# A change to a kernel

A Trainium2 kernel in Tile for eight cores. Each change is traced through the code before it is run; then its result is given, and at the end why.

## The inputs

From the reference program:

~~~python
kernel_name = 'mk_prb_d1_jaxref_r8_b2efb3'
~~~

The reference program's inputs, by name, type and shape, before any split over the cores:

~~~text
L0_attn_x: bfloat16 [8, 1024, 128]
L0_attn_ln_w: bfloat16 [128]
L0_attn_ln_b: bfloat16 [128]
L0_attn_W_in: bfloat16 [772, 128]
L0_attn_conv_w: bfloat16 [512, 4]
L0_attn_conv_b: bfloat16 [512]
L0_attn_dt_bias: bfloat16 [4]
L0_attn_A_log: bfloat16 [4]
L0_attn_D: bfloat16 [4]
L0_attn_rms_w: bfloat16 [256]
L0_attn_W_out: bfloat16 [128, 256]
L0_ffn_kernel_router_DE: bfloat16 [128, 8]
L0_ffn_kernel_gating_EDF: bfloat16 [8, 128, 256]
L0_ffn_kernel_up_EDF: bfloat16 [8, 128, 256]
L0_ffn_kernel_down_EFD: bfloat16 [8, 256, 128]
~~~

## The kernel

This version passes the check below.

~~~python
import concourse.bass as bass
from concourse import mybir
from concourse.replica_groups import (
    PhysicalAddress,
    get_dma_mask_from_physical,
    logical_to_physical_core_id,
)
F32 = mybir.dt.float32
BF16 = mybir.dt.bfloat16
ACT = mybir.ActivationFunctionType
ALU = mybir.AluOpType
AX = mybir.AxisListType
P = 128
NT = 8
H = 4
EPS = 1e-5
GROUPS = [list(range(8))]
def input_shard_spec():
    return {"L0_attn_x": (("core_a", "core_b", "hbm"), None, None)}
def kernel(tc, ins, outs):
    nc = tc.nc
    pe, dve, act, pool, sp = nc.tensor, nc.vector, nc.scalar, nc.gpsimd, nc.sync
    x_d = ins["L0_attn_x"]
    out_d = outs[0]
    with (
        tc.sbuf_pool(name="const", bufs=1) as cst,
        tc.sbuf_pool(name="work", bufs=3) as wk,
        tc.psum_pool(name="fp", bufs=4) as fpp,
        tc.psum_pool(name="sp", bufs=2) as spp,
        tc.psum_pool(name="acc", bufs=2) as accp,
    ):
        pid = sp.partition_id()
        def psf(shape, dt=F32, name="psf"):
            return fpp.tile(shape, dt, name=name, tag="psf")
        def pss(shape, dt=F32, name="pss"):
            return spp.tile(shape, dt, name=name, tag="pss")
        act.preload_act_table_set("natural_log_exp_and_others")
        x_t = cst.tile([P, NT, P], BF16, name="x_t")
        xv = x_d[0].rearrange("(q p j) d -> p q (j d)", p=P, j=2)
        for hf in range(2):
            sp.dma_start(out=x_t[:, 4 * hf : 4 * hf + 4, :].rearrange("p (q j) d -> p q (j d)", j=2),
                         in_=xv[:, 2 * hf : 2 * hf + 2, :])
        wxbc = cst.tile([P, 4, P], BF16, name="wxbc")
        sp.dma_start(out=wxbc[:], in_=ins["L0_attn_W_in"][256:768, :].rearrange("(c b) d -> c b d", b=4))
        cw = cst.tile([P, 4, 4], BF16, name="cw")
        act.dma_start(out=cw[:], in_=ins["L0_attn_conv_w"].rearrange("(c b) k -> c b k", b=4))
        wzr = cst.tile([P, 2, P], BF16, name="wzr")
        act.dma_start(out=wzr[:], in_=ins["L0_attn_W_in"][0:256, :].rearrange("(c b) d -> c b d", b=2))
        wdt = cst.tile([H, P], BF16, name="wdt")
        act.dma_start(out=wdt[:], in_=ins["L0_attn_W_in"][768:772, :])
        hv = cst.tile([P, 3, H], BF16, name="hv")
        hvk = ("L0_attn_dt_bias", "L0_attn_A_log", "L0_attn_D")
        lnw = cst.tile([P, 2], BF16, name="lnw")
        wr = cst.tile([P, 8], BF16, name="wr")
        sp.dma_start(out=wr[:], in_=ins["L0_ffn_kernel_router_DE"][:, :])
        act.dma_start(out=lnw[:, 0:1], in_=ins["L0_attn_ln_w"][:, None])
        sp.dma_start(out=lnw[:, 1:2], in_=ins["L0_attn_ln_b"][:, None])
        act.dma_start(out=hv[:, 0, :], in_=ins[hvk[0]][None, :].to_broadcast([P, H]))
        sp.dma_start(out=hv[:, 1, :], in_=ins[hvk[1]][None, :].to_broadcast([P, H]))
        wg = cst.tile([P, 8, 256], BF16, name="wg")
        wu = cst.tile([P, 8, 256], BF16, name="wu")
        wd = cst.tile([P, 8, 2, P], BF16, name="wd")
        ones_f = cst.tile([P, P], F32, name="ones_f")
        pool.memset(ones_f[:], 1.0)
        def tri(dt, op, sgn, name):
            t = cst.tile([P, P], dt, name=name)
            pool.affine_select(out=t[:], in_=ones_f[:], compare_op=op, fill=0.0, base=0,
                               pattern=[[sgn, P]], channel_multiplier=-sgn)
            return t
        ident = tri(BF16, ALU.is_equal, 1, "ident")
        sc = []
        for k in range(4):
            s_ = cst.tile([P, 4, P], BF16, name=f"sc{k}")
            pool.tensor_tensor(s_[:], wxbc[:], cw[:, :, k : k + 1].to_broadcast([P, 4, P]), op=ALU.mult)
            sc.append(s_)
        ones_b = cst.tile([P, P], BF16, name="ones_b")
        pool.memset(ones_b[:], 1.0)
        gt_b = tri(BF16, ALU.is_gt, -1, "gt_b")
        le_b = tri(BF16, ALU.is_ge, 1, "le_b")
        le_f = tri(F32, ALU.is_ge, 1, "le_f")
        gt_f = tri(F32, ALU.is_gt, -1, "gt_f")
        pool.dma_start(out=hv[:, 2, :], in_=ins[hvk[2]][None, :].to_broadcast([P, H]))
        cbias = cst.tile([P, 2], BF16, name="cbias")
        pool.dma_start(out=cbias[:], in_=ins["L0_attn_conv_b"][256:512].rearrange("(b c) -> c b", c=P))
        cbrow = cst.tile([1, 256], BF16, name="cbrow")
        pool.dma_start(out=cbrow[:], in_=ins["L0_attn_conv_b"][None, 0:256])
        rw = cst.tile([P, 2], BF16, name="rw")
        pool.dma_start(out=rw[:], in_=ins["L0_attn_rms_w"].rearrange("(b c) -> c b", c=P))
        wo = cst.tile([P, 256], BF16, name="wo")
        pool.dma_start(out=wo[:], in_=ins["L0_attn_W_out"][:, :])
        mhalf = cst.tile([P, 2], F32, name="mhalf")
        pool.memset(mhalf[:], -0.5)
        sp.dma_start(out=wg[:], in_=ins["L0_ffn_kernel_gating_EDF"].rearrange("e d f -> d e f"))
        sp.dma_start(out=wu[:], in_=ins["L0_ffn_kernel_up_EDF"].rearrange("e d f -> d e f"))
        sp.dma_start(out=wd[:], in_=ins["L0_ffn_kernel_down_EFD"].rearrange("e (f b) d -> f e b d", b=2))
        st = cst.tile([P, NT, 6], F32, name="st")
        mv = cst.tile([P, NT, 2], F32, name="mv")
        vv = cst.tile([P, 2, NT], F32, name="vv")
        rs12 = cst.tile([P, 2, NT], F32, name="rs12")
        nb = cst.tile([P, NT], F32, name="nb")
        xn = cst.tile([P, NT, P], BF16, name="xn")
        hs = cst.tile([P, NT, P], BF16, name="hs")
        rs1, rs2 = rs12[:, 0, :], rs12[:, 1, :]
        for hf in range(2):
            s4 = slice(4 * hf, 4 * hf + 4)
            for t in range(4 * hf, 4 * hf + 4):
                dve.bn_stats(out=st[:, t, :], in_=x_t[:, t, :])
            for t in range(4 * hf, 4 * hf + 4):
                dve.bn_aggr(out=mv[:, t, :], in_=st[:, t, :])
            dve.tensor_scalar(vv[:, 0, s4], mv[:, s4, 1], EPS, None, op0=ALU.add)
            dve.tensor_scalar(vv[:, 1, s4], mv[:, s4, 1], 1.0 + EPS, EPS * EPS, op0=ALU.mult, op1=ALU.add)
            act.activation(vv[:, :, s4], vv[:, :, s4], ACT.Ln)
            act.activation(rs12[:, :, s4], vv[:, :, s4], ACT.Exp, scale=-0.5)
        xT = cst.tile([P, NT * P], BF16, name="xT")
        px = psf([P, NT, P], BF16)
        for t in range(NT):
            pe.transpose(px[:, t, :], x_t[:, t, :], ident[:])
        act.copy(xT[:], px[:].rearrange("p a b -> p (a b)"))
        lnwf = cst.tile([P, 2], F32, name="lnwf")
        dve.tensor_copy(lnwf[:], lnw[:])
        hvf = cst.tile([P, 3, H], F32, name="hvf")
        dve.tensor_copy(hvf[:, 0:2], hv[:, 0:2])
        negA = cst.tile([P, H], F32, name="negA")
        act.activation(negA[:], hvf[:, 1, :], ACT.Exp)
        act.preload_act_table_set("softplus")
        hT = cst.tile([P, 3 + NT * P], BF16, name="hT")
        dve.memset(hT[:, 0:3], 0.0)
        xnT = cst.tile([P, NT * P], BF16, name="xnT")
        for hf in range(2):
            s4 = slice(4 * hf, 4 * hf + 4)
            ph = pss([P, 4, P], BF16)
            for t in range(4 * hf, 4 * hf + 4):
                dve.tensor_scalar(hs[:, t, :], x_t[:, t, :], mv[:, t, 0:1], rs2[:, t : t + 1],
                                  op0=ALU.subtract, op1=ALU.mult)
                pe.transpose(ph[:, t - 4 * hf, :], hs[:, t, :], ident[:])
            for q in range(2):
                o = 3 + 512 * hf + 256 * q
                dve.tensor_scalar(hT[:, o : o + 256].rearrange("p (a j) -> p j a", j=2),
                                  ph[:, 2 * q : 2 * q + 2, :], lnwf[:, 0:1], lnwf[:, 1:2],
                                  op0=ALU.mult, op1=ALU.add)
        dve.scalar_tensor_tensor(nb[:], mv[:, :, 0], -1.0, rs1, op0=ALU.mult, op1=ALU.mult)
        wdtT = cst.tile([P, H], BF16, name="wdtT")
        pdt = pss([P, H], BF16)
        pe.transpose(pdt[:, :], wdt[:], ident[0:H, 0:H])
        act.copy(wdtT[:], pdt[:, :])
        wkT = cst.tile([P, 4, 512], BF16, name="wkT")
        for k in range(4):
            pw = psf([P, 4, P], BF16)
            for b in range(4):
                pe.transpose(pw[:, b, :], sc[k][:, b, :], ident[:])
            act.copy(wkT[:, k, :].rearrange("p (c b) -> p b c", b=4), pw[:])
        wz = cst.tile([P, 256], BF16, name="wz")
        pz = pss([P, 2, P], BF16)
        for b in range(2):
            pe.transpose(pz[:, b, :], wzr[:, b, :], ident[:])
        act.copy(wz[:].rearrange("p (c b) -> p b c", b=2), pz[:])
        pd = pss([P, NT, H])
        for t in range(NT):
            pe.matmul(pd[:, t, :], lhsT=hT[:, 3 + t * P : 3 + (t + 1) * P], rhs=wdtT[:], start=True, stop=True)
        dtr = cst.tile([P, NT, H], F32, name="dtr")
        dve.tensor_tensor(dtr[:], pd[:], hvf[:, None, 0, :].to_broadcast([P, NT, H]), op=ALU.add)
        dts = cst.tile([P, NT, H], F32, name="dts")
        act.activation(dts[:], dtr[:], ACT.Softplus)
        act.preload_act_table_set("exp_and_others")
        a = cst.tile([P, NT, H], F32, name="a")
        dve.scalar_tensor_tensor(a[:], dts[:], -1.0, negA[:, None, :].to_broadcast([P, NT, H]),
                                 op0=ALU.mult, op1=ALU.mult)
        a_b = cst.tile([P, NT, H], BF16, name="a_b")
        dve.tensor_copy(a_b[:], a[:])
        af = a[:].rearrange("p c h -> p (c h)")
        pc = pss([P, 3, NT * H])
        pe.matmul(pc[:, 0, :], lhsT=le_f[:], rhs=af, start=True, stop=True)
        pe.matmul(pc[:, 1, :], lhsT=gt_f[:], rhs=af, start=True, stop=True)
        pe.matmul(pc[:, 2, :], lhsT=ones_f[:], rhs=af, start=True, stop=True)
        ea = cst.tile([P, 3, NT, H], F32, name="ea")
        act.activation(ea[:].rearrange("p k c h -> p (k c h)"), pc[:].rearrange("p k f -> p (k f)"), ACT.Exp)
        E_t = cst.tile([P, NT, H, P], BF16, name="E_t")
        for c in range(NT):
            R = wk.tile([P, H, P], BF16, name="R")
            if c % 3 == 2:
                pool.affine_select(out=R[:], in_=a[:, c, :, None].to_broadcast([P, H, P]), compare_op=ALU.is_ge,
                                   fill=0.0, base=0, pattern=[[0, H], [1, P]], channel_multiplier=-1)
            else:
                dve.tensor_tensor(R[:], le_b[:, None, :].to_broadcast([P, H, P]),
                                  a_b[:, c, :, None].to_broadcast([P, H, P]), op=ALU.mult)
            pD = pss([P, H * P])
            pe.matmul(pD[:], lhsT=gt_b[:], rhs=R[:].rearrange("p h l -> p (h l)"), start=True, stop=True)
            act.activation(E_t[:, c, :, :].rearrange("p h l -> p (h l)"), pD[:], ACT.Exp)
        pn = psf([P, NT, P], BF16)
        for t in range(NT):
            act.activation(xn[:, t, :], x_t[:, t, :], ACT.Identity, bias=nb[:, t : t + 1], scale=rs1[:, t : t + 1])
            pe.transpose(pn[:, t, :], xn[:, t, :], ident[:])
        act.copy(xnT[:], pn[:].rearrange("p a b -> p (a b)"))
        pr = psf([P, 9, 8])
        for t in range(NT):
            pe.matmul(pr[:, t, :], lhsT=xT[:, t * P : (t + 1) * P], rhs=wr[:], start=True, stop=True)
        pe.matmul(pr[:, 8, :], lhsT=ones_b[:], rhs=wr[:], start=True, stop=True)
        cs = cst.tile([P, 8], F32, name="cs")
        dve.tensor_copy(cs[:], pr[:, 8, :])
        lg = cst.tile([P, NT, 8], F32, name="lg")
        mcs = cst.tile([P, NT, 8], F32, name="mcs")
        dve.tensor_tensor(mcs[:], mv[:, :, 0:1].to_broadcast([P, NT, 8]),
                          cs[:, None, :].to_broadcast([P, NT, 8]), op=ALU.mult)
        dve.tensor_tensor(lg[:], pr[:, 0:8, :], mcs[:], op=ALU.subtract)
        dve.tensor_tensor(lg[:], lg[:], rs12[:, 0, :, None].to_broadcast([P, NT, 8]), op=ALU.mult)
        red = cst.tile([P, NT], F32, name="red")
        dve.reduce_max(red[:], lg[:], axis=AX.X)
        dve.tensor_tensor(lg[:], lg[:], red[:, :, None].to_broadcast([P, NT, 8]), op=ALU.subtract)
        pb = cst.tile([P, NT, 8], F32, name="pb")
        act.activation(pb[:], lg[:], ACT.Exp)
        sm = cst.tile([P, NT], F32, name="sm")
        dve.reduce_sum(sm[:], pb[:], axis=AX.X)
        dve.reciprocal(sm[:], sm[:])
        dve.tensor_tensor(pb[:], pb[:], sm[:, :, None].to_broadcast([P, NT, 8]), op=ALU.mult)
        m8 = cst.tile([P, NT, 8], F32, name="m8")
        for t in range(NT):
            dve.max(out=m8[:, t, :], in_=pb[:, t, :])
        mm = cst.tile([P, NT, 8], F32, name="mm")
        pool.memset(mm[:], -5.0)
        dve.tensor_copy(mm[:, :, 0:2], m8[:, :, 0:2])
        left = cst.tile([P, NT, 8], F32, name="left")
        for t in range(NT):
            dve.match_replace(out=left[:, t, :], in_to_replace=mm[:, t, :], in_values=pb[:, t, :], imm_value=-1.0)
        ew = cst.tile([P, NT, 8], F32, name="ew")
        dve.tensor_tensor(ew[:], pb[:], m8[:, :, 0:1].to_broadcast([P, NT, 8]), op=ALU.subtract)
        act.activation(ew[:], ew[:], ACT.Exp)
        dve.scalar_tensor_tensor(ew[:], left[:], -1.0, ew[:], op0=ALU.is_equal, op1=ALU.mult)
        dve.reduce_sum(sm[:], ew[:], axis=AX.X)
        dve.reciprocal(sm[:], sm[:])
        w_b = cst.tile([P, 8, NT], BF16, name="w_b")
        dve.tensor_tensor(w_b[:].rearrange("p e t -> p t e"), ew[:],
                          sm[:, :, None].to_broadcast([P, NT, 8]), op=ALU.mult)
        pwt = psf([64, P], BF16)
        pe.transpose(pwt[:], w_b[:].rearrange("p e t -> p (e t)"), ident[:])
        wT = cst.tile([64, P], BF16, name="wT")
        dve.tensor_copy(wT[:], pwt[:])
        w_dram = nc.dram_tensor("w_scratch", [64, P], BF16)
        sp.dma_start(out=w_dram[:, :], in_=wT[:])
        wb = cst.tile([P, 8, NT * P], BF16, name="wb")
        for hf in range(2):
            src = w_dram[:, :].rearrange("(e t) p -> e (t p)", e=8)[:, hf * 512 : (hf + 1) * 512]
            sp.dma_start(out=wb[:, :, hf * 512 : (hf + 1) * 512], in_=src[None, :, :].to_broadcast([P, 8, 512]))
        cbf = cst.tile([P, 2], F32, name="cbf")
        pool.tensor_copy(cbf[:], cbias[:])
        rwf = cst.tile([P, 2], F32, name="rwf")
        pool.tensor_copy(rwf[:], rw[:])
        pool.tensor_copy(hvf[:, 2], hv[:, 2])
        DI = cst.tile([P, H, P], BF16, name="DI")
        pool.tensor_tensor(DI[:], ident[:, None, :].to_broadcast([P, H, P]),
                           hvf[:, 2, :, None].to_broadcast([P, H, P]), op=ALU.mult)
        dd = cst.tile([P, NT, H], F32, name="dd")
        pool.tensor_tensor(dd[:], dts[:], ea[:, 1], op=ALU.mult)
        woT = cst.tile([P, 2, P], BF16, name="woT")
        def prep_wo():
            pwo = pss([P, 2, P], BF16)
            for b in range(2):
                pe.transpose(pwo[:, b, :], wo[:, b * P : (b + 1) * P], ident[:])
            for b in range(2):
                act.mul(woT[:, b, :], pwo[:, b, :], rwf[:, b : b + 1])
        bcT = cst.tile([P, 2, NT * P], BF16, name="bcT")
        X = cst.tile([P, NT, 256], BF16, name="X")
        sz = cst.tile([P, NT, 256], BF16, name="sz")
        Bt = cst.tile([P, NT, P], BF16, name="Bt")
        Gm = cst.tile([P, NT, P], BF16, name="Gm")
        Xdt = cst.tile([P, NT, H, 64], BF16, name="Xdt")
        Xdec = cst.tile([P, NT, H, 64], BF16, name="Xdec")
        def proj_bc(hf, b):
            pb_ = psf([P, 512])
            for k in range(4):
                pe.matmul(pb_[:], lhsT=wkT[:, k, 256 + b * P : 256 + (b + 1) * P],
                          rhs=hT[:, hf * 512 + k : hf * 512 + k + 512], start=(k == 0), stop=(k == 3))
            act.activation(bcT[:, b, hf * 512 : (hf + 1) * 512], pb_[:], ACT.Silu, bias=cbf[:, b : b + 1])
        def proj_x(t2):
            px2 = psf([P, 2, 256])
            for j in range(2):
                t = 2 * t2 + j
                for k in range(4):
                    pe.matmul(px2[:, j, :], lhsT=hT[:, t * P + k : t * P + k + P], rhs=wkT[:, k, 0:256],
                              start=(j == 0 and k == 0), stop=False, skip_group_check=True)
                pe.matmul(px2[:, j, :], lhsT=ones_b[0:1, :], rhs=cbrow[:], start=False, stop=True,
                          skip_group_check=True)
            act.activation(X[:, 2 * t2 : 2 * t2 + 2, :].rearrange("p a b -> p (a b)"),
                           px2[:].rearrange("p a b -> p (a b)"), ACT.Silu)
            for c in (2 * t2, 2 * t2 + 1):
                xc = X[:, c, :].rearrange("p (h q) -> p h q", h=H)
                pool.tensor_tensor(Xdt[:, c], xc, dts[:, c, :, None].to_broadcast([P, H, 64]), op=ALU.mult)
                if c < NT - 1:
                    pool.tensor_tensor(Xdec[:, c], xc, dd[:, c, :, None].to_broadcast([P, H, 64]), op=ALU.mult)
        def proj_z(t2):
            pz2 = psf([P, 2, 256])
            for j in range(2):
                t = 2 * t2 + j
                pe.matmul(pz2[:, j, :], lhsT=hT[:, 3 + t * P : 3 + t * P + P], rhs=wz[:], start=True, stop=True)
            act.activation(sz[:, 2 * t2 : 2 * t2 + 2, :].rearrange("p a b -> p (a b)"),
                           pz2[:].rearrange("p a b -> p (a b)"), ACT.Silu)
        def prep_g(hf):
            s4 = slice(4 * hf, 4 * hf + 4)
            pbt = pss([P, 4, P], BF16)
            for j in range(4):
                c = 4 * hf + j
                pe.transpose(pbt[:, j, :], bcT[:, 0, c * P : (c + 1) * P], ident[:])
            dve.tensor_copy(Bt[:, s4, :], pbt[:])
            pg = pss([P, 4, P])
            for j in range(4):
                c = 4 * hf + j
                pe.matmul(pg[:, j, :], lhsT=bcT[:, 0, c * P : (c + 1) * P], rhs=bcT[:, 1, c * P : (c + 1) * P],
                          start=True, stop=True)
            dve.tensor_tensor(Gm[:, s4, :], pg[:], le_b[:, None, :].to_broadcast([P, 4, P]), op=ALU.mult)
        S = cst.tile([P, H, 64], F32, name="S")
        Sb = cst.tile([P, NT, 256], BF16, name="Sb")
        y = cst.tile([P, NT, 256], BF16, name="y")
        yn = cst.tile([P, NT, 256], BF16, name="yn")
        ss = cst.tile([P, NT], F32, name="ss")
        rsy = cst.tile([P, NT], F32, name="rsy")
        ynT = cst.tile([P, 2, NT * P], BF16, name="ynT")
        def scan(c):
            M = wk.tile([P, H, P], BF16, name="M")
            dve.tensor_tensor(M[:], E_t[:, c], Gm[:, c, None, :].to_broadcast([P, H, P]), op=ALU.mult)
            pY = pss([P, 2, H, 64])
            if c > 0:
                pe.matmul(pY[:, 1].rearrange("p h q -> p (h q)"), lhsT=bcT[:, 1, c * P : (c + 1) * P],
                          rhs=Sb[:, c, :], start=True, stop=True, skip_group_check=True)
                yo = wk.tile([P, H, 64], BF16, name="yo")
                dve.tensor_tensor(yo[:], pY[:, 1], ea[:, 0, c, :, None].to_broadcast([P, H, 64]), op=ALU.mult)
            for h in range(H):
                pe.matmul(pY[:, 0, h, :], lhsT=DI[:, h, :], rhs=X[:, c, h * 64 : (h + 1) * 64],
                          start=(c == 0 and h == 0), stop=False, skip_group_check=True)
            for h in range(H):
                pe.matmul(pY[:, 0, h, :], lhsT=M[:, h, :], rhs=Xdt[:, c, h, :],
                          start=False, stop=(c == 0), skip_group_check=True)
            if c > 0:
                pe.matmul(pY[:, 0].rearrange("p h q -> p (h q)"), lhsT=ident[:],
                          rhs=yo[:].rearrange("p h q -> p (h q)"), start=False, stop=True, skip_group_check=True)
            if c < NT - 1:
                pS = pss([P, H, 64])
                pe.matmul(pS[:].rearrange("p h q -> p (h q)"), lhsT=Bt[:, c, :],
                          rhs=Xdec[:, c].rearrange("p h q -> p (h q)"), start=True, stop=True)
                if c == 0:
                    dve.tensor_copy(S[:], pS[:])
                else:
                    pool.tensor_tensor(S[:], S[:], ea[:, 2, c, :, None].to_broadcast([P, H, 64]), op=ALU.mult)
                    dve.tensor_tensor(S[:], S[:], pS[:], op=ALU.add)
                pool.tensor_copy(Sb[:, c + 1, :], S[:].rearrange("p h q -> p (h q)"))
            dve.tensor_tensor(y[:, c, :], pY[:, 0].rearrange("p h q -> p (h q)"), sz[:, c, :], op=ALU.mult)
            sq = wk.tile([P, 256], BF16, name="sq")
            act.activation(sq[:], y[:, c, :], ACT.Square, accum_out=ss[:, c : c + 1])
        def norm_y(q):
            s2 = slice(2 * q, 2 * q + 2)
            dve.tensor_scalar(rsy[:, s2], ss[:, s2], 1.0 / 256.0, EPS, op0=ALU.mult, op1=ALU.add)
            pool.tensor_tensor(rsy[:, s2], rsy[:, s2], mhalf[:], op=ALU.pow)
            py = pss([P, 2, 2, P], BF16)
            for c in (2 * q, 2 * q + 1):
                act.mul(yn[:, c, :], y[:, c, :], rsy[:, c : c + 1])
                for b in range(2):
                    pe.transpose(py[:, b, c - 2 * q, :], yn[:, c, b * P : (b + 1) * P], ident[:])
            dve.tensor_copy(ynT[:, :, q * 256 : (q + 1) * 256].rearrange("p b (a l) -> p b a l", a=2), py[:])
        accs = {}
        def ffn(q, e):
            sl = slice(q * 256, (q + 1) * 256)
            pool.tensor_tensor(wb[:, e, sl], wb[:, e, sl], xnT[:, sl], op=ALU.mult)
            pg = psf([P, 2, 256])
            pu = psf([P, 2, 256])
            for f in range(2):
                pe.matmul(pg[:, f, :], lhsT=wg[:, e, f::2], rhs=xnT[:, sl], start=True, stop=True)
            for f in range(2):
                pe.matmul(pu[:, f, :], lhsT=wu[:, e, f::2], rhs=wb[:, e, sl], start=True, stop=True)
            sg = wk.tile([P, 2, 256], BF16, name="sg")
            act.activation(sg[:].rearrange("p a b -> p (a b)"), pg[:].rearrange("p a b -> p (a b)"), ACT.Silu)
            hh = wk.tile([P, 2, 256], BF16, name="hh")
            dve.tensor_tensor(hh[:], sg[:], pu[:], op=ALU.mult)
            if e == 0:
                accs[q] = accp.tile([P, 4, P], F32, name="acc")
                for j in range(2):
                    for src in (xT, xnT):
                        pe.matmul(accs[q][:, j, :], lhsT=src[:, q * 256 + j * P : q * 256 + (j + 1) * P],
                                  rhs=ident[:], start=(j == 0 and src is xT), stop=False, skip_group_check=True)
            for f in range(2):
                for j in range(2):
                    pe.matmul(accs[q][:, j, :], lhsT=hh[:, f, j * P : (j + 1) * P], rhs=wd[:, e, f, :],
                              start=False, stop=False, skip_group_check=True)
        finA = cst.tile([P, 3, 256], BF16, name="finA")
        finB = cst.tile([P, 1, 256], BF16, name="finB")
        def finish(q):
            for j in range(2):
                for b in range(2):
                    pe.matmul(accs[q][:, j, :], lhsT=ynT[:, b, q * 256 + j : (q + 1) * 256 : 2], rhs=woT[:, b, :],
                              start=False, stop=(b == 1), skip_group_check=True)
            dst = finA[:, q, :] if q < 3 else finB[:, 0, :]
            act.copy(dst, accs[q][:, 0:2, :].rearrange("p a b -> p (a b)"))
        for hf in range(2):
            for b in range(2):
                proj_bc(hf, b)
            prep_g(hf)
            for t2 in (2 * hf, 2 * hf + 1):
                proj_x(t2)
                proj_z(t2)
        prep_wo()
        units = [(q, e) for q in range(4) for e in range(8)]
        u = 0
        for c in range(NT):
            scan(c)
            for _ in range(2):
                ffn(*units[u])
                u += 1
            if c % 2 == 1:
                norm_y(c // 2)
        finish(0)
        everyA = cst.tile([P, 8, 3, 256], BF16, name="everyA")
        everyB = cst.tile([P, 8, 1, 256], BF16, name="everyB")
        ov = out_d.rearrange("r (q p j) d -> p r q (j d)", p=P, j=2)
        for _ in range(8):
            ffn(*units[u])
            u += 1
        finish(1)
        finish(2)
        for _ in range(2):
            ffn(*units[u])
            u += 1
        with tc.collective(replica_groups=GROUPS, shared_outs=[everyA[:], everyB[:]], sems=2) as cc:
            def send(i, fin, every):
                for arm in tc.SwitchCoreId([mybir.EngineType.Pool], n=128):
                    me = arm.logical % 8
                    base = arm.logical - me
                    def phys(rank):
                        return logical_to_physical_core_id(base + rank, arm.node_id_4, trn_type="TRN2")
                    root = phys(0)
                    masks = {q: get_dma_mask_from_physical(phys(q), root) for q in range(1, 8)}
                    if me == 0:
                        if i == 0:
                            cc.wait_entry_barrier(synchronizes=[everyA[:], everyB[:]])
                        cc.wait_inc(cc.sems[i], sum(m.bit_count() for m in masks.values()), acquire=[every[:]])
                    else:
                        pa = PhysicalAddress.from_phys(root, node_id=arm.node_id_4)
                        cc.remote_dma(every[:, me].rearrange("p a b -> p (a b)"),
                                      fin[:].rearrange("p a b -> p (a b)"),
                                      remote_sem=cc.sems[i], pid=pa.pnc, routing_id=pa.rid,
                                      dma_engine_mask=masks[me])
            send(0, finA, everyA)
            for _ in range(6):
                ffn(*units[u])
                u += 1
            finish(3)
            with tc.If(pid == 0):
                sp.dma_start(out=ov[:, 0, 0:3, :], in_=finA[:])
                for q in range(1, 8):
                    sp.dma_start(out=ov[:, q, 0:3, :], in_=everyA[:, q])
            send(1, finB, everyB)
            with tc.If(pid == 0):
                sp.dma_start(out=ov[:, 0, 3, :], in_=finB[:, 0])
                sp.dma_start(out=ov[:, 1:8, 3, :], in_=everyB[:, 1:8, 0])
~~~

## The check

Each version is built for the chip and then run in the instruction-level simulator with its race detector on. The run must end, and the outputs must be finite and agree with the reference within bounds. A version can fail by a data race, a semaphore race, a deadlock, NaN or inf, wrong values, a read of memory that it has not written, or a refusal by the build. The simulator fills memory that was never written with NaN and refuses most reads of bytes that still belong to an earlier tile. Tile gives a tile its slot at its first write; tiles of one tag take their slots in the order in which the code first writes them, while other ready work may be reordered; a deadlock over slots is found when the kernel is built.

## Change 1, to the kernel above

~~~diff
--- before.py
+++ after.py
@@ -45,18 +45,15 @@
         cw = cst.tile([P, 4, 4], BF16, name="cw")
         act.dma_start(out=cw[:], in_=ins["L0_attn_conv_w"].rearrange("(c b) k -> c b k", b=4))
         wzr = cst.tile([P, 2, P], BF16, name="wzr")
-        act.dma_start(out=wzr[:], in_=ins["L0_attn_W_in"][0:256, :].rearrange("(c b) d -> c b d", b=2))
         wdt = cst.tile([H, P], BF16, name="wdt")
+        wr = cst.tile([P, 8], BF16, name="wr")
+        act.dma_start(out=wr[:], in_=ins["L0_ffn_kernel_router_DE"][:, :])
         act.dma_start(out=wdt[:], in_=ins["L0_attn_W_in"][768:772, :])
+        sp.dma_start(out=wzr[:], in_=ins["L0_attn_W_in"][0:256, :].rearrange("(c b) d -> c b d", b=2))
+        lnw = cst.tile([P, 2], BF16, name="lnw")
+        sp.dma_start(out=lnw[:, 0:1], in_=ins["L0_attn_ln_w"][:, None])
         hv = cst.tile([P, 3, H], BF16, name="hv")
         hvk = ("L0_attn_dt_bias", "L0_attn_A_log", "L0_attn_D")
-        lnw = cst.tile([P, 2], BF16, name="lnw")
-        wr = cst.tile([P, 8], BF16, name="wr")
-        sp.dma_start(out=wr[:], in_=ins["L0_ffn_kernel_router_DE"][:, :])
-        act.dma_start(out=lnw[:, 0:1], in_=ins["L0_attn_ln_w"][:, None])
-        sp.dma_start(out=lnw[:, 1:2], in_=ins["L0_attn_ln_b"][:, None])
-        act.dma_start(out=hv[:, 0, :], in_=ins[hvk[0]][None, :].to_broadcast([P, H]))
-        sp.dma_start(out=hv[:, 1, :], in_=ins[hvk[1]][None, :].to_broadcast([P, H]))
         wg = cst.tile([P, 8, 256], BF16, name="wg")
         wu = cst.tile([P, 8, 256], BF16, name="wu")
         wd = cst.tile([P, 8, 2, P], BF16, name="wd")
@@ -68,28 +65,26 @@
                                pattern=[[sgn, P]], channel_multiplier=-sgn)
             return t
         ident = tri(BF16, ALU.is_equal, 1, "ident")
+        pool.dma_start(out=hv[:, 1, :], in_=ins[hvk[1]][None, :].to_broadcast([P, H]))
+        pool.dma_start(out=lnw[:, 1:2], in_=ins["L0_attn_ln_b"][:, None])
+        pool.dma_start(out=hv[:, 0, :], in_=ins[hvk[0]][None, :].to_broadcast([P, H]))
         sc = []
         for k in range(4):
             s_ = cst.tile([P, 4, P], BF16, name=f"sc{k}")
-            pool.tensor_tensor(s_[:], wxbc[:], cw[:, :, k : k + 1].to_broadcast([P, 4, P]), op=ALU.mult)
             sc.append(s_)
+        cwf = cst.tile([P, 4, 4], F32, name="cwf")
+        for k in range(1, 4):
+            pool.tensor_tensor(sc[k][:], wxbc[:], cw[:, :, k : k + 1].to_broadcast([P, 4, P]), op=ALU.mult)
         ones_b = cst.tile([P, P], BF16, name="ones_b")
         pool.memset(ones_b[:], 1.0)
         gt_b = tri(BF16, ALU.is_gt, -1, "gt_b")
         le_b = tri(BF16, ALU.is_ge, 1, "le_b")
         le_f = tri(F32, ALU.is_ge, 1, "le_f")
         gt_f = tri(F32, ALU.is_gt, -1, "gt_f")
-        pool.dma_start(out=hv[:, 2, :], in_=ins[hvk[2]][None, :].to_broadcast([P, H]))
-        cbias = cst.tile([P, 2], BF16, name="cbias")
-        pool.dma_start(out=cbias[:], in_=ins["L0_attn_conv_b"][256:512].rearrange("(b c) -> c b", c=P))
-        cbrow = cst.tile([1, 256], BF16, name="cbrow")
-        pool.dma_start(out=cbrow[:], in_=ins["L0_attn_conv_b"][None, 0:256])
-        rw = cst.tile([P, 2], BF16, name="rw")
-        pool.dma_start(out=rw[:], in_=ins["L0_attn_rms_w"].rearrange("(b c) -> c b", c=P))
-        wo = cst.tile([P, 256], BF16, name="wo")
-        pool.dma_start(out=wo[:], in_=ins["L0_attn_W_out"][:, :])
         mhalf = cst.tile([P, 2], F32, name="mhalf")
         pool.memset(mhalf[:], -0.5)
+        mm = cst.tile([P, NT, 8], F32, name="mm")
+        pool.memset(mm[:], -5.0)
         sp.dma_start(out=wg[:], in_=ins["L0_ffn_kernel_gating_EDF"].rearrange("e d f -> d e f"))
         sp.dma_start(out=wu[:], in_=ins["L0_ffn_kernel_up_EDF"].rearrange("e d f -> d e f"))
         sp.dma_start(out=wd[:], in_=ins["L0_ffn_kernel_down_EFD"].rearrange("e (f b) d -> f e b d", b=2))
@@ -97,101 +92,75 @@
         mv = cst.tile([P, NT, 2], F32, name="mv")
         vv = cst.tile([P, 2, NT], F32, name="vv")
         rs12 = cst.tile([P, 2, NT], F32, name="rs12")
-        nb = cst.tile([P, NT], F32, name="nb")
         xn = cst.tile([P, NT, P], BF16, name="xn")
         hs = cst.tile([P, NT, P], BF16, name="hs")
         rs1, rs2 = rs12[:, 0, :], rs12[:, 1, :]
+        xT = cst.tile([P, NT * P], BF16, name="xT")
+        lnwf = cst.tile([P, 2], F32, name="lnwf")
+        hvf = cst.tile([P, 3, H], F32, name="hvf")
+        negA = cst.tile([P, H], F32, name="negA")
+        hT = cst.tile([P, 3 + NT * P], BF16, name="hT")
+        xnT = cst.tile([P, NT * P], BF16, name="xnT")
+        wkT = cst.tile([P, 4, 512], BF16, name="wkT")
+        wdtT = cst.tile([P, H], BF16, name="wdtT")
+        wz = cst.tile([P, 256], BF16, name="wz")
+        dve.memset(hT[:, 0:3], 0.0)
+        early = tc.manual_schedule(engines={mybir.EngineType.Activation, mybir.EngineType.DVE})
+        early.__enter__()
         for hf in range(2):
             s4 = slice(4 * hf, 4 * hf + 4)
+            px = psf([P, 4, P], BF16)
             for t in range(4 * hf, 4 * hf + 4):
                 dve.bn_stats(out=st[:, t, :], in_=x_t[:, t, :])
+                pe.transpose(px[:, t - 4 * hf, :], x_t[:, t, :], ident[:])
             for t in range(4 * hf, 4 * hf + 4):
                 dve.bn_aggr(out=mv[:, t, :], in_=st[:, t, :])
             dve.tensor_scalar(vv[:, 0, s4], mv[:, s4, 1], EPS, None, op0=ALU.add)
             dve.tensor_scalar(vv[:, 1, s4], mv[:, s4, 1], 1.0 + EPS, EPS * EPS, op0=ALU.mult, op1=ALU.add)
+            act.copy(xT[:, hf * 512 : (hf + 1) * 512], px[:].rearrange("p a b -> p (a b)"))
             act.activation(vv[:, :, s4], vv[:, :, s4], ACT.Ln)
             act.activation(rs12[:, :, s4], vv[:, :, s4], ACT.Exp, scale=-0.5)
-        xT = cst.tile([P, NT * P], BF16, name="xT")
-        px = psf([P, NT, P], BF16)
-        for t in range(NT):
-            pe.transpose(px[:, t, :], x_t[:, t, :], ident[:])
-        act.copy(xT[:], px[:].rearrange("p a b -> p (a b)"))
-        lnwf = cst.tile([P, 2], F32, name="lnwf")
+        dve.tensor_copy(cwf[:], cw[:])
+        dve.tensor_copy(hvf[:, 0:2], hv[:, 0:2])
         dve.tensor_copy(lnwf[:], lnw[:])
-        hvf = cst.tile([P, 3, H], F32, name="hvf")
-        dve.tensor_copy(hvf[:, 0:2], hv[:, 0:2])
-        negA = cst.tile([P, H], F32, name="negA")
+        for b in range(4):
+            dve.tensor_scalar_mul(sc[0][:, b, :], wxbc[:, b, :], cwf[:, b, 0:1])
         act.activation(negA[:], hvf[:, 1, :], ACT.Exp)
         act.preload_act_table_set("softplus")
-        hT = cst.tile([P, 3 + NT * P], BF16, name="hT")
-        dve.memset(hT[:, 0:3], 0.0)
-        xnT = cst.tile([P, NT * P], BF16, name="xnT")
-        for hf in range(2):
-            s4 = slice(4 * hf, 4 * hf + 4)
+        pdt = pss([P, H], BF16)
+        pe.transpose(pdt[:, :], wdt[:], ident[0:H, 0:H])
+        act.copy(wdtT[:], pdt[:, :])
+        pz = pss([P, 2, P], BF16)
+        for b in range(2):
+            pe.transpose(pz[:, b, :], wzr[:, b, :], ident[:])
+        act.copy(wz[:].rearrange("p (c b) -> p b c", b=2), pz[:])
+        def wk_fold(k):
+            pw = psf([P, 4, P], BF16)
+            for b in range(4):
+                pe.transpose(pw[:, b, :], sc[k][:, b, :], ident[:])
+            act.copy(wkT[:, k, :].rearrange("p (c b) -> p b c", b=4), pw[:])
+        wk_fold(0)
+        for hf in range(2):
             ph = pss([P, 4, P], BF16)
             for t in range(4 * hf, 4 * hf + 4):
                 dve.tensor_scalar(hs[:, t, :], x_t[:, t, :], mv[:, t, 0:1], rs2[:, t : t + 1],
                                   op0=ALU.subtract, op1=ALU.mult)
                 pe.transpose(ph[:, t - 4 * hf, :], hs[:, t, :], ident[:])
-            for q in range(2):
-                o = 3 + 512 * hf + 256 * q
-                dve.tensor_scalar(hT[:, o : o + 256].rearrange("p (a j) -> p j a", j=2),
-                                  ph[:, 2 * q : 2 * q + 2, :], lnwf[:, 0:1], lnwf[:, 1:2],
-                                  op0=ALU.mult, op1=ALU.add)
-        dve.scalar_tensor_tensor(nb[:], mv[:, :, 0], -1.0, rs1, op0=ALU.mult, op1=ALU.mult)
-        wdtT = cst.tile([P, H], BF16, name="wdtT")
-        pdt = pss([P, H], BF16)
-        pe.transpose(pdt[:, :], wdt[:], ident[0:H, 0:H])
-        act.copy(wdtT[:], pdt[:, :])
-        wkT = cst.tile([P, 4, 512], BF16, name="wkT")
-        for k in range(4):
-            pw = psf([P, 4, P], BF16)
-            for b in range(4):
-                pe.transpose(pw[:, b, :], sc[k][:, b, :], ident[:])
-            act.copy(wkT[:, k, :].rearrange("p (c b) -> p b c", b=4), pw[:])
-        wz = cst.tile([P, 256], BF16, name="wz")
-        pz = pss([P, 2, P], BF16)
-        for b in range(2):
-            pe.transpose(pz[:, b, :], wzr[:, b, :], ident[:])
-        act.copy(wz[:].rearrange("p (c b) -> p b c", b=2), pz[:])
+            if hf == 1:
+                for q in range(2):
+                    o = 3 + 256 * q
+                    dve.tensor_scalar(hT[:, o : o + 256].rearrange("p (a j) -> p j a", j=2),
+                                      ph0[:, 2 * q : 2 * q + 2, :], lnwf[:, 0:1], lnwf[:, 1:2],
+                                      op0=ALU.mult, op1=ALU.add)
+            ph0 = ph
+        wk_fold(1)
+        for q in range(2):
+            act.activation(hT[:, 515 + 256 * q : 515 + 256 * (q + 1)].rearrange("p (a j) -> p j a", j=2),
+                           ph0[:, 2 * q : 2 * q + 2, :], ACT.Identity, bias=lnwf[:, 1:2], scale=lnwf[:, 0:1])
         pd = pss([P, NT, H])
         for t in range(NT):
             pe.matmul(pd[:, t, :], lhsT=hT[:, 3 + t * P : 3 + (t + 1) * P], rhs=wdtT[:], start=True, stop=True)
-        dtr = cst.tile([P, NT, H], F32, name="dtr")
-        dve.tensor_tensor(dtr[:], pd[:], hvf[:, None, 0, :].to_broadcast([P, NT, H]), op=ALU.add)
-        dts = cst.tile([P, NT, H], F32, name="dts")
-        act.activation(dts[:], dtr[:], ACT.Softplus)
-        act.preload_act_table_set("exp_and_others")
-        a = cst.tile([P, NT, H], F32, name="a")
-        dve.scalar_tensor_tensor(a[:], dts[:], -1.0, negA[:, None, :].to_broadcast([P, NT, H]),
-                                 op0=ALU.mult, op1=ALU.mult)
-        a_b = cst.tile([P, NT, H], BF16, name="a_b")
-        dve.tensor_copy(a_b[:], a[:])
-        af = a[:].rearrange("p c h -> p (c h)")
-        pc = pss([P, 3, NT * H])
-        pe.matmul(pc[:, 0, :], lhsT=le_f[:], rhs=af, start=True, stop=True)
-        pe.matmul(pc[:, 1, :], lhsT=gt_f[:], rhs=af, start=True, stop=True)
-        pe.matmul(pc[:, 2, :], lhsT=ones_f[:], rhs=af, start=True, stop=True)
-        ea = cst.tile([P, 3, NT, H], F32, name="ea")
-        act.activation(ea[:].rearrange("p k c h -> p (k c h)"), pc[:].rearrange("p k f -> p (k f)"), ACT.Exp)
-        E_t = cst.tile([P, NT, H, P], BF16, name="E_t")
-        for c in range(NT):
-            R = wk.tile([P, H, P], BF16, name="R")
-            if c % 3 == 2:
-                pool.affine_select(out=R[:], in_=a[:, c, :, None].to_broadcast([P, H, P]), compare_op=ALU.is_ge,
-                                   fill=0.0, base=0, pattern=[[0, H], [1, P]], channel_multiplier=-1)
-            else:
-                dve.tensor_tensor(R[:], le_b[:, None, :].to_broadcast([P, H, P]),
-                                  a_b[:, c, :, None].to_broadcast([P, H, P]), op=ALU.mult)
-            pD = pss([P, H * P])
-            pe.matmul(pD[:], lhsT=gt_b[:], rhs=R[:].rearrange("p h l -> p (h l)"), start=True, stop=True)
-            act.activation(E_t[:, c, :, :].rearrange("p h l -> p (h l)"), pD[:], ACT.Exp)
-        pn = psf([P, NT, P], BF16)
-        for t in range(NT):
-            act.activation(xn[:, t, :], x_t[:, t, :], ACT.Identity, bias=nb[:, t : t + 1], scale=rs1[:, t : t + 1])
-            pe.transpose(pn[:, t, :], xn[:, t, :], ident[:])
-        act.copy(xnT[:], pn[:].rearrange("p a b -> p (a b)"))
-        pr = psf([P, 9, 8])
+        pr = pss([P, 9, 8])
         for t in range(NT):
             pe.matmul(pr[:, t, :], lhsT=xT[:, t * P : (t + 1) * P], rhs=wr[:], start=True, stop=True)
         pe.matmul(pr[:, 8, :], lhsT=ones_b[:], rhs=wr[:], start=True, stop=True)
@@ -206,24 +175,60 @@
         red = cst.tile([P, NT], F32, name="red")
         dve.reduce_max(red[:], lg[:], axis=AX.X)
         dve.tensor_tensor(lg[:], lg[:], red[:, :, None].to_broadcast([P, NT, 8]), op=ALU.subtract)
+        dtr = cst.tile([P, NT, H], F32, name="dtr")
+        dve.tensor_tensor(dtr[:], pd[:], hvf[:, None, 0, :].to_broadcast([P, NT, H]), op=ALU.add)
+        dts = cst.tile([P, NT, H], F32, name="dts")
+        act.activation(dts[:], dtr[:], ACT.Softplus)
+        act.preload_act_table_set("exp_and_others")
+        a = cst.tile([P, NT, H], F32, name="a")
+        dve.scalar_tensor_tensor(a[:], dts[:], -1.0, negA[:, None, :].to_broadcast([P, NT, H]),
+                                 op0=ALU.mult, op1=ALU.mult)
+        a_b = cst.tile([P, NT, H], BF16, name="a_b")
+        dve.tensor_copy(a_b[:], a[:])
+        Rs = []
+        for c in range(NT):
+            R = cst.tile([P, H, P], BF16, name=f"R{c}")
+            Rs.append(R)
+        for c in (0, 2, 4, 5, 7):
+            pool.affine_select(out=Rs[c][:], in_=a[:, c, :, None].to_broadcast([P, H, P]), compare_op=ALU.is_ge,
+                               fill=0.0, base=0, pattern=[[0, H], [1, P]], channel_multiplier=-1)
+        for c in (1, 3):
+            dve.tensor_tensor(Rs[c][:], le_b[:, None, :].to_broadcast([P, H, P]),
+                              a_b[:, c, :, None].to_broadcast([P, H, P]), op=ALU.mult)
+        af = a[:].rearrange("p c h -> p (c h)")
+        pc = pss([P, 3, NT * H])
+        pe.matmul(pc[:, 0, :], lhsT=le_f[:], rhs=af, start=True, stop=True)
+        pe.matmul(pc[:, 1, :], lhsT=gt_f[:], rhs=af, start=True, stop=True)
+        pe.matmul(pc[:, 2, :], lhsT=ones_f[:], rhs=af, start=True, stop=True)
+        ea = cst.tile([P, 3, NT, H], F32, name="ea")
+        E_t = cst.tile([P, NT, H, P], BF16, name="E_t")
         pb = cst.tile([P, NT, 8], F32, name="pb")
+        sm = cst.tile([P, NT], F32, name="sm")
+        m8 = cst.tile([P, NT, 8], F32, name="m8")
+        left = cst.tile([P, NT, 8], F32, name="left")
+        ew = cst.tile([P, NT, 8], F32, name="ew")
         act.activation(pb[:], lg[:], ACT.Exp)
-        sm = cst.tile([P, NT], F32, name="sm")
+        act.activation(ea[:].rearrange("p k c h -> p (k c h)"), pc[:].rearrange("p k f -> p (k f)"), ACT.Exp)
         dve.reduce_sum(sm[:], pb[:], axis=AX.X)
         dve.reciprocal(sm[:], sm[:])
         dve.tensor_tensor(pb[:], pb[:], sm[:, :, None].to_broadcast([P, NT, 8]), op=ALU.mult)
-        m8 = cst.tile([P, NT, 8], F32, name="m8")
         for t in range(NT):
             dve.max(out=m8[:, t, :], in_=pb[:, t, :])
-        mm = cst.tile([P, NT, 8], F32, name="mm")
-        pool.memset(mm[:], -5.0)
+        dve.tensor_tensor(ew[:], pb[:], m8[:, :, 0:1].to_broadcast([P, NT, 8]), op=ALU.subtract)
         dve.tensor_copy(mm[:, :, 0:2], m8[:, :, 0:2])
-        left = cst.tile([P, NT, 8], F32, name="left")
         for t in range(NT):
             dve.match_replace(out=left[:, t, :], in_to_replace=mm[:, t, :], in_values=pb[:, t, :], imm_value=-1.0)
-        ew = cst.tile([P, NT, 8], F32, name="ew")
-        dve.tensor_tensor(ew[:], pb[:], m8[:, :, 0:1].to_broadcast([P, NT, 8]), op=ALU.subtract)
-        act.activation(ew[:], ew[:], ACT.Exp)
+        dve.tensor_tensor(Rs[6][:], le_b[:, None, :].to_broadcast([P, H, P]),
+                          a_b[:, 6, :, None].to_broadcast([P, H, P]), op=ALU.mult)
+        for c in range(NT):
+            pD = (psf if c % 2 else pss)([P, H * P])
+            pe.matmul(pD[:], lhsT=gt_b[:], rhs=Rs[c][:].rearrange("p h l -> p (h l)"), start=True, stop=True)
+            act.activation(E_t[:, c, :, :].rearrange("p h l -> p (h l)"), pD[:], ACT.Exp)
+            if c == 3:
+                act.activation(ew[:], ew[:], ACT.Exp)
+            if c in (4, 5):
+                wk_fold(c - 2)
+        act.preload_act_table_set("silu_and_others")
         dve.scalar_tensor_tensor(ew[:], left[:], -1.0, ew[:], op0=ALU.is_equal, op1=ALU.mult)
         dve.reduce_sum(sm[:], ew[:], axis=AX.X)
         dve.reciprocal(sm[:], sm[:])
@@ -240,6 +245,23 @@
         for hf in range(2):
             src = w_dram[:, :].rearrange("(e t) p -> e (t p)", e=8)[:, hf * 512 : (hf + 1) * 512]
             sp.dma_start(out=wb[:, :, hf * 512 : (hf + 1) * 512], in_=src[None, :, :].to_broadcast([P, 8, 512]))
+        for hf in range(2):
+            pn = psf([P, 4, P], BF16)
+            for t in range(4 * hf, 4 * hf + 4):
+                dve.tensor_scalar(xn[:, t, :], x_t[:, t, :], mv[:, t, 0:1], rs1[:, t : t + 1],
+                                  op0=ALU.subtract, op1=ALU.mult)
+                pe.transpose(pn[:, t - 4 * hf, :], xn[:, t, :], ident[:])
+            dve.tensor_copy(xnT[:, hf * 512 : (hf + 1) * 512], pn[:].rearrange("p a b -> p (a b)"))
+        early.__exit__(None, None, None)
+        cbias = cst.tile([P, 2], BF16, name="cbias")
+        pool.dma_start(out=cbias[:], in_=ins["L0_attn_conv_b"][256:512].rearrange("(b c) -> c b", c=P))
+        cbrow = cst.tile([1, 256], BF16, name="cbrow")
+        pool.dma_start(out=cbrow[:], in_=ins["L0_attn_conv_b"][None, 0:256])
+        pool.dma_start(out=hv[:, 2, :], in_=ins[hvk[2]][None, :].to_broadcast([P, H]))
+        wo = cst.tile([P, 256], BF16, name="wo")
+        pool.dma_start(out=wo[:], in_=ins["L0_attn_W_out"][:, :])
+        rw = cst.tile([P, 2], BF16, name="rw")
+        pool.dma_start(out=rw[:], in_=ins["L0_attn_rms_w"].rearrange("(b c) -> c b", c=P))
         cbf = cst.tile([P, 2], F32, name="cbf")
         pool.tensor_copy(cbf[:], cbias[:])
         rwf = cst.tile([P, 2], F32, name="rwf")
@@ -306,7 +328,6 @@
                 pe.matmul(pg[:, j, :], lhsT=bcT[:, 0, c * P : (c + 1) * P], rhs=bcT[:, 1, c * P : (c + 1) * P],
                           start=True, stop=True)
             dve.tensor_tensor(Gm[:, s4, :], pg[:], le_b[:, None, :].to_broadcast([P, 4, P]), op=ALU.mult)
-        S = cst.tile([P, H, 64], F32, name="S")
         Sb = cst.tile([P, NT, 256], BF16, name="Sb")
         y = cst.tile([P, NT, 256], BF16, name="y")
         yn = cst.tile([P, NT, 256], BF16, name="yn")
@@ -332,15 +353,15 @@
                 pe.matmul(pY[:, 0].rearrange("p h q -> p (h q)"), lhsT=ident[:],
                           rhs=yo[:].rearrange("p h q -> p (h q)"), start=False, stop=True, skip_group_check=True)
             if c < NT - 1:
-                pS = pss([P, H, 64])
-                pe.matmul(pS[:].rearrange("p h q -> p (h q)"), lhsT=Bt[:, c, :],
-                          rhs=Xdec[:, c].rearrange("p h q -> p (h q)"), start=True, stop=True)
-                if c == 0:
-                    dve.tensor_copy(S[:], pS[:])
-                else:
-                    pool.tensor_tensor(S[:], S[:], ea[:, 2, c, :, None].to_broadcast([P, H, 64]), op=ALU.mult)
-                    dve.tensor_tensor(S[:], S[:], pS[:], op=ALU.add)
-                pool.tensor_copy(Sb[:, c + 1, :], S[:].rearrange("p h q -> p (h q)"))
+                pS = pss([P, 256])
+                pe.matmul(pS[:], lhsT=Bt[:, c, :], rhs=Xdec[:, c].rearrange("p h q -> p (h q)"),
+                          start=True, stop=(c == 0))
+                if c > 0:
+                    Sd = wk.tile([P, H, 64], BF16, name="Sd")
+                    pool.tensor_tensor(Sd[:], Sb[:, c, :].rearrange("p (h q) -> p h q", h=H),
+                                       ea[:, 2, c, :, None].to_broadcast([P, H, 64]), op=ALU.mult)
+                    pe.matmul(pS[:], lhsT=ident[:], rhs=Sd[:].rearrange("p h q -> p (h q)"), start=False, stop=True)
+                act.copy(Sb[:, c + 1, :], pS[:])
             dve.tensor_tensor(y[:, c, :], pY[:, 0].rearrange("p h q -> p (h q)"), sz[:, c, :], op=ALU.mult)
             sq = wk.tile([P, 256], BF16, name="sq")
             act.activation(sq[:], y[:, c, :], ACT.Square, accum_out=ss[:, c : c + 1])
@@ -350,14 +371,17 @@
             pool.tensor_tensor(rsy[:, s2], rsy[:, s2], mhalf[:], op=ALU.pow)
             py = pss([P, 2, 2, P], BF16)
             for c in (2 * q, 2 * q + 1):
-                act.mul(yn[:, c, :], y[:, c, :], rsy[:, c : c + 1])
+                dve.tensor_scalar_mul(yn[:, c, :], y[:, c, :], rsy[:, c : c + 1])
                 for b in range(2):
                     pe.transpose(py[:, b, c - 2 * q, :], yn[:, c, b * P : (b + 1) * P], ident[:])
             dve.tensor_copy(ynT[:, :, q * 256 : (q + 1) * 256].rearrange("p b (a l) -> p b a l", a=2), py[:])
         accs = {}
         def ffn(q, e):
             sl = slice(q * 256, (q + 1) * 256)
-            pool.tensor_tensor(wb[:, e, sl], wb[:, e, sl], xnT[:, sl], op=ALU.mult)
+            if q < 2:
+                dve.tensor_tensor(wb[:, e, sl], wb[:, e, sl], xnT[:, sl], op=ALU.mult)
+            else:
+                pool.tensor_tensor(wb[:, e, sl], wb[:, e, sl], xnT[:, sl], op=ALU.mult)
             pg = psf([P, 2, 256])
             pu = psf([P, 2, 256])
             for f in range(2):
~~~

### Trace

1. Hunks in order.
 - Loads: `wr` to the act queue, `wzr` to sp, and `hv[:,0/1]` and `lnw[:,1:2]` to pool. `cwf` is new. `sc[0]` leaves pool. The `cbias`, `cbrow`, `rw`, `wo`, `hv[:,2]` loads move later, and `mm` moves earlier.
 - Prologue: a `manual_schedule` over Activation and DVE. `px` is split in two, `pr` moves from tag psf to pss, `nb` is removed, and half of `hT` goes to act.
 - Softmax and `E_t`: eight constant tiles `R0..R7`, `pD` alternating pss and psf, `wk_fold(2)` and `(3)` inside the loop, and a silu preload.
 - `xn` on dve, with `pn` in halves.
 - Scan: `S` is dropped, `pS` becomes [P,256], `Sd` is new, act writes `Sb`.
 - `norm_y` scales `yn` on dve; `ffn` scales `wb` on dve for q<2.

2. Does each moved name have a writer before its first read? `hvk` is set before the pool DMA that uses it. `cw` arrives on the act queue, then `dve.tensor_copy(cwf[:], cw[:])`, then `cwf[:, b, 0:1]`. Both halves of `lnw` are loaded before `lnwf`. `mm` gets its memset before its dve copy of columns 0:2. `cbias`, `cbrow`, `rw`, `wo` and `hv[:,2]` are loaded after `early.__exit__`, ahead of `cbf`, `rwf`, `hvf[:, 2]`, and the later calls of `proj_x` and `prep_wo`. `nb` and `S` have no remaining reader. No gap exists here.

3. Is `sc[0]` the same product? Formerly, element (c,b,d) was wxbc times cw[c,b,0]. Now the loop takes `wxbc[:, b, :]` times `cwf[:, b, 0:1]`, a [P,1] scalar in fp32. This is the same value, with k=1..3 still on pool, so all four tiles are written.

4. Does `ph0` read the right tile? At hf=0 the `if` is skipped and `ph0 = ph` stores tile 0. At hf=1 the dve code reads `ph0`, still tile 0, into columns 3..515. Then `ph0` becomes tile 1, and act writes 515..771 and 771..1027. `hT` has 3+1024 = 1027 columns. The activation computes scale*in+bias with `lnwf` columns 0 and 1, as the dve form did. The view `p j a` is [128,2,128], matching `ph0[:, 2q:2q+2, :]`. All columns are covered.

5. With act and dve order fixed, can pss slots form a cycle? The pss order is pdt, pz, ph(0), ph(1), pd, pr, pc, pD0, pD2, pD4, pD6 on two slots.
 - ph(0) needs pdt drained by `act.copy(wdtT...)`, and ph(1) needs pz drained. Both copies precede any act instruction that needs ph.
 - act's negA waits for dve's `hvf`, then wk_fold(0) waits for dve's `sc[0]`; both come before dve's `hs` work.
 - pd needs ph(0) drained by dve, which happens before dve reads pd. pr needs ph(1) drained by act, whose `hT` writes come before Softplus.
 - dve reads pr (`cs`, `lg`) and then pd (`dtr`). The pd matmuls need `hT` and `wdtT`, and the pr matmuls need `xT`, `wr` and, for the ninth, `ones_b`.
 - pc reuses a slot after pd or pr is read. pD0 takes the other. pD2 needs `ea` done, and act issues `ea` before pD0's exp.

 No instruction waits on a later one of its own queue.

6. psf order: px0, px1, wk0, wk1, pD1, pD3, wk2, pD5, wk3, pD7, pwt, pn0, pn1 on four slots. Up to pwt, entry n needs entry n-4 drained: pD1 needs the px0 copy, wk2 needs wk0, pD7 needs pD3, and pwt needs wk2; pn0 and pn1 take a slot drained by then. Each drain is an earlier act instruction. pwt also needs `w_b` on dve, which needs act's `ew` exp at c=3, before wk2. That order closes.

7. Can the in-order queues block each other in the softmax? act waits for `lg` at `pb`; dve finishes `lg` before `dtr`. act's Softplus waits for `dtr`, then act does `pb` and `ea`. dve does `a`, `a_b`, `Rs[1]`, `Rs[3]`, then waits for `pb`. act then needs pD0..pD3, from pool's R0 and R2 and dve's R1 and R3, already issued. act's `ew` exp waits for the dve subtract. dve goes on through `left` and `Rs[6]` to the `scalar_tensor_tensor` that waits for that exp. pD6 needs `Rs[6]`, which dve issues before that wait. The chain terminates.

8. Are all R tiles written? Pool writes 0,2,4,5,7, and dve writes 1,3,6: eight in total. Both forms keep a where l>=p. The affine_select condition, -p + l >= 0, is that of `le_b`. Pool reads `a` in SBUF, so no PSUM operand reaches it.

9. Does `ew` change by the reorder? The subtract now precedes `match_replace`, which reads `mm` and `pb` and writes `left`; none of those is `ew`. The value is the same. `xn` is (x-mean)*rs1, equal to x*rs1 - mean*rs1. `pn` halves hold tiles 0..3 and 4..7 for columns 0..511 and 512..1023.

10. Scan, c=0: pS with start and stop both true, then `act.copy(Sb[:, 1, :], pS[:])`. c=3: pS starts with Bt·Xdec, pool makes `Sd` = Sb[3]*ea[2], the ident matmul adds it with start=False, and act writes Sb[4]. c=7 skips. Could the second matmul overwrite? The Trainium skill's PSUM page says a matmul without `first_mm` adds where the bit is set. The first matmul set all 256 columns and no other tile shares that live bank, so it adds.

11. Can scan's pss slots stall? pY(c) and pS(c) hold the two. pS(c) depends on Sb[c], written by act after pS(c-1); pY(c+1) needs a free slot, that of pS(c) after act's copy or that of pY(c) drained by the `y` multiply, which depends on yo, M and X only. There is no dependence on pY(c+1), so no cycle. `norm_y`'s py follows drained tiles in the same way.

12. Numerics: the state is now rounded to bf16 at each chunk instead of staying fp32. Formerly `Sb` was already that rounding for the output; now up to six steps of relative 2^-8 at most accumulate, damped by exp of a negative sum. This is the same order as the bf16 operands elsewhere. The bound itself is unprinted.

13. New engine operands: `dve.tensor_scalar_mul` on `yn` has an fp32 [P,1] scalar in SBUF. dve multiplies `wb` and `xnT`, both from partition 0, so the different-quadrant hazard is absent. Table loads: Softplus runs after its preload and Exp after its own. The set name `silu_and_others` is not listed by the Trainium skill, though it follows the naming used there; no printed line refutes it.

14. Space: R goes from 3 KiB to 8 KiB, S (1 KiB) leaves, Sd adds 1.5 KiB; growth is small. PSUM tags stay at 4+2+2 = 8 banks, and no tile exceeds 2 KiB.

15. Weighing: no certain fault was found. The riskiest new access is the fixed act/dve order against two pss slots, closed by `act.copy(wdtT[:], pdt[:, :])` and the `ea` activation preceding the pD loop. Residual risks are the bf16 state and the preload name. The forecast is a pass.

Verdict before the run: it passes the check (chance of passing: 84 in 100).

### Result

The version passed the check.

## Why change 1 passed

A near version read memory that it had not written, or went out of bounds:

~~~text
concourse.bass_interp.WorkerFailure: Worker process crashed during simulation: 1 (exit code 1), 2 (exit code 1), 3 (exit code 1), 4 (exit code 1), 5 (exit code 1), 6 (exit code 1), 7 (exit code 1), 8 (exit code 1)
Worker 1 raised RuntimeError: Attempt to read data for sbuf tensor R6_311 (id: 60) accessed memory that's uninitialized
(The other workers' errors are in this exception's `raised`, and on stderr.)
~~~

From that version to this one:

~~~diff
--- before.py
+++ after.py
@@ -219,4 +219,6 @@
         for t in range(NT):
             dve.match_replace(out=left[:, t, :], in_to_replace=mm[:, t, :], in_values=pb[:, t, :], imm_value=-1.0)
+        dve.tensor_tensor(Rs[6][:], le_b[:, None, :].to_broadcast([P, H, P]),
+                          a_b[:, 6, :, None].to_broadcast([P, H, P]), op=ALU.mult)
         for c in range(NT):
             pD = (psf if c % 2 else pss)([P, H * P])
@@ -234,6 +236,4 @@
         dve.tensor_tensor(w_b[:].rearrange("p e t -> p t e"), ew[:],
                           sm[:, :, None].to_broadcast([P, NT, 8]), op=ALU.mult)
-        dve.tensor_tensor(Rs[6][:], le_b[:, None, :].to_broadcast([P, H, P]),
-                          a_b[:, 6, :, None].to_broadcast([P, H, P]), op=ALU.mult)
         pwt = psf([64, P], BF16)
         pe.transpose(pwt[:], w_b[:].rearrange("p e t -> p (e t)"), ident[:])
~~~

The easiest place to break was the coverage of the eight `R` tiles, because their writers are now scattered. Pool writes those in `for c in (0, 2, 4, 5, 7):`, dve writes `for c in (1, 3):`, and tile 6 stands alone, after the `match_replace` loop. The pD loop reads `Rs[c][:]` for every c, so each writer must stand above it in the code.

The line that keeps this right is `dve.tensor_tensor(Rs[6][:], le_b...`, placed just before `for c in range(NT):`.

In the near version the same line stood after the `w_b` product, below the loop. The c=6 matmul then read a tile that no earlier instruction had written, and the message names it: "sbuf tensor R6_311 ... accessed memory that's uninitialized". The moved `Rs[6]` write is the only difference between the two versions.

The rule comes from the code and the message together: Tile takes dependencies from the order in which accesses are traced, so a write traced after a read cannot feed it.

In the new place, the write also comes before dve's `scalar_tensor_tensor` on `ew`, which waits for act's exp at c=3. Its inputs `le_b` and `a_b` are complete earlier.

On a chip. No chip run of this version is shown, and a pass in the simulator leaves that open.

The trace in hindsight. The forecast was right. Step 8 counted the tiles, five on Pool and three on dve, a count that the near version meets as well. The order that matters, `Rs[6]` written ahead of the pD loop, is touched only in step 7, as the order against the dve wait: "pD6 needs `Rs[6]`, which dve issues before that wait".

Step 15 ranked the slot order as the riskiest access rather than this placement.

Step 11 is false in "which depends on yo, M and X only": the multiply also needs `DI`, `Xdt` and `sz`, and for c>0 the `yo` it lists depends on pY(c) itself, through `pY[:, 1]`. Its conclusion holds. That half is written by the first matmul of the same tile, so nothing waits on a later tile.

Step 12 counts too few roundings: from c=1 on, each step also rounds `Sd` to bf16. The pass settles for this check the two doubts left open in steps 12 and 13: the bf16 state and the name `silu_and_others`.

To carry over. When a loop that built and consumed one tile per trip is split into scattered writers and a later consuming loop, check for every index that its write is traced above the consumer, as well as that some line writes it.
